# A change to a kernel

A Trainium2 kernel in raw Bass. Each change is traced through the code before it is run; then its result is given, and at the end why.

## The inputs

From the reference program:

~~~python
kernel_name = 'mk_flamingo_gated_d4_seqx_r8_df3f8c'
~~~

The reference program's inputs, by name, type and shape:

~~~text
x: float32 [4, 256, 128]
ctx_1024: float32 [4, 64, 128]
mask_BxS2_ik0: int32 [4, 64]
g_xattn: float32 [4]
g_ffn: float32 [4]
L0_xattn_Wq: float32 [128, 128]
L0_xattn_bq: float32 [128]
L0_xattn_Wk: float32 [128, 128]
L0_xattn_bk: float32 [128]
L0_xattn_Wv: float32 [128, 128]
L0_xattn_bv: float32 [128]
L0_xattn_Wp: float32 [128, 128]
L0_xattn_bp: float32 [128]
L0_ffn_router_weight: float32 [64, 128]
L0_ffn_expert_bias: float32 [64]
L0_ffn_w1: float32 [64, 128, 64]
L0_ffn_w2: float32 [64, 64, 128]
L0_ffn_sw1: float32 [256, 128]
L0_ffn_sw2: float32 [128, 256]
L1_xattn_w_q: float32 [128, 128]
L1_xattn_w_k: float32 [128, 128]
L1_xattn_w_v: float32 [128, 128]
L1_xattn_w_o: float32 [128, 128]
L1_ffn_sim_matrix: float32 [128, 16]
L1_ffn_gates: float32 [16]
L1_ffn_q_proj: float32 [16, 128, 64]
L1_ffn_k_proj: float32 [16, 128, 64]
L1_ffn_v_proj: float32 [16, 128, 64]
L1_ffn_o_proj: float32 [16, 64, 128]
L2_xattn_Wq: float32 [128, 128]
L2_xattn_Wk: float32 [128, 128]
L2_xattn_Wv: float32 [128, 128]
L2_xattn_Wo: float32 [128, 128]
L2_ffn_Wr: float32 [128, 8]
L2_ffn_br: float32 [8]
L2_ffn_W1: float32 [8, 128, 512]
L2_ffn_b1: float32 [8, 512]
L2_ffn_W2: float32 [8, 512, 128]
L2_ffn_b2: float32 [8, 128]
L3_xattn_Wq: float32 [1024, 128]
L3_xattn_Wk: float32 [256, 128]
L3_xattn_Wv: float32 [256, 128]
L3_xattn_Wo: float32 [128, 1024]
L3_ffn_w_gate: int32 [384, 128]
L3_ffn_w_up: int32 [384, 128]
L3_ffn_w_down: int32 [128, 384]
~~~

## The kernel

This version passes the check below. Parts that the changes do not touch are left out, as marked.

~~~python
from contextlib import ExitStack
import numpy as np
import concourse.bass as bass
from concourse import mybir
F32 = mybir.dt.float32
F32R = mybir.dt.float32r
I32 = mybir.dt.int32
ALU = mybir.AluOpType
ACT = mybir.ActivationFunctionType
AX = mybir.AxisListType
P = 128
B, T, C = 4, 256, 128
NT = B * T // P
KEYS = 64
H, D = 16, 8
EPS = 1e-5
BIG = 1e30
E0, K0, HID0, CAP0 = 64, 6, 64, 48
SH0 = 256
E1, D1 = 16, 64
# ... lines 21 to 24 left out
FMIN = float(np.finfo(np.float32).min)
PACKS = {
# ... lines 27 to 38 left out
LATER = {"moe2a": ("w1_0", E2 * HID2), "moe2b": ("w2_0", E2 * HID2 // P * C)}
# ... lines 40 to 46 left out
def flamingo_blocks(nc, packed, ints, out):
    ctx = ExitStack()
    with ctx:
        def sb(name, shape, dt=F32):
            return ctx.enter_context(nc.sbuf_tensor(name, shape, dt))
# ... lines 52 to 55 left out
        where, ctx_in, low = {}, {}, {}
        for pk, fields in PACKS.items():
            sp, n = spans(fields)
            if pk in ("moe0a", "moe0b"):
                t, low[pk] = twice("in_" + pk, [P, n])
            else:
                t = sb("in_" + pk, [P, n])
            ctx_in[pk] = t[:]
            for name, (a, z) in sp.items():
                where[name] = ctx_in[pk][:, a:z]
        w2place, w2hi = twice("w2_high", [P, E0 * HID0 + SH0])
# ... lines 67 to 70 left out
        ipk = sb("in_ints", [P, n], I32)
        fpk = ipk[:].bitcast(F32)
        for name, (a, z) in sp.items():
            where[name] = fpk[:, a:z]
        def w(name):
            return where[name]
        X = w("x").rearrange("p (t c) -> p t c", c=C)
        ident = w("ident")
        row0 = w("rows0").rearrange("p (k c) -> p k c", c=C)
        hm = w("headmask")
        ones = sb("ones", [P, P])
        half_neg = sb("half_neg", [P, E1])
# ... lines 83 to 97 left out
        kT = sb("kT", [P, 2, B * KEYS])
        w1place, w1hi = twice("w1_high", [P, E0 * HID0 + SH0])
        kblk4 = w1place[:, 0:B * H * KEYS].rearrange("p (b n) -> p b n", b=B)
        kblk = {2: sb("kblk2", [P, B, H * KEYS]), 4: kblk4}
        v18 = {2: sb("v18_2", [P, B, H * (D + 1)]), 4: sb("v18_4", [P, B, H * (D + 1)])}
        A6 = kblk[2]
        VO6 = kblk4.rearrange("p b (k c) -> p b k c", c=C)
        kT6 = kT
        S, S_r = twice("scores", [P, 6, 512])
        PT, PT_r = twice("probsT", [P, 4, 512])
# ... lines 108 to 114 stand in the diff
        sel = sb("chosen", [P, NT, E0])
        wts = sb("weights", [P, 4, E0])
        rs = sb("rsum", [P, NT, 1])
        GG = sb("gates_tok", [P, 4, 2 * E0])
        gT = sb("gateT", [P, B * T], F32R)
        gT3 = gT[0:64, :]
        rows32 = sb("rows32", [64, E1], F32R)
        pair16 = sb("pair16", [64, E1 * D1], F32R)
        simn = sb("sim_n", [P, E1])
        simss = sb("sim_sumsq", [P, E1])
        siminv = sb("sim_inv", [P, E1])
        simsq = sb("sim_sq", [P, E1])
        sgate = sb("sgate", [P, E1])
        ss = sb("sumsq", [P, NT])
        rn = sb("rnorm", [P, NT])
        lg = sb("logits16", [P, NT, E1])
        on = sb("active16", [P, NT, E1])
        fb = sb("fallback16", [P, NT, E1])
        topin2 = sb("topin16", [P, NT, 6 + E1])
        rep2 = sb("replaced16", [P, NT, 6 + E1])
# ... lines 135 to 137 left out
        with nc.sbuf_tensor("spread64", [P, E0 * HID0], F32R) as early:
            spread64 = early
# ... lines 140 to 147 left out
        H1, at = carve(E0 * HID0, 2, 512)
# ... lines 149 to 157 left out
        v3d, at = carve(at, B, 2, 2 * D1)
# ... lines 159 to 175 left out
        PS = ctx.enter_context(nc.psum_tensor("banks", [P, 8, 512], F32))
        def sem(name):
            return ctx.enter_context(nc.semaphore(name))
        load = {pk: sem("load_" + pk) for pk in list(PACKS) + list(LATER) + ["mixw", "gqa"]}
        load_ints = sem("load_ints")
        stored = sem("stored")
        names = """consts half_set gain_set spread_set rows_set ints_cast dve_step pool_step
            ln_var ln_rstd ln_h ln_T hT hT_hi hT_lo w_hi w_lo h_hi h_lo out_ready resid
            k0_mm k0_sub k0_exp k0_soft kv0_mm kvb_set q0_mm q0_sub q0_exp q0_soft q0T_mm q0T_set kvo_mm
            kT_mm kT_set kblk_set v_mm v18_set sim_sq sim_mm sim_ss sim_pw sim_set sg_exp
            o_tok pv_out oT_mm oT_set q_mm q_set sc_mm sc_sub sc_exp sc_sum sc_norm PT_mm PT_set pv_mm
            r1_mm r1_exp sel_set pos_mm gg_set ggT_mm gT_set mA mG h1 hg hg_used acc_evac
# ... lines 188 to 190 left out
            y5_mm yt_set y5T_mm y5_set kT6_mm kT6_set vT6_mm vT6_set A6_mm A6_set vo_mm vo_set
            gu_mm silu7 h7_set""".split()
        sig = {n: sem(n) for n in names}
        block = ctx.enter_context(nc.Block())
        HALF = 512
        STEPS1 = (E0 * HID0 + SH0) // P
# ... lines 197 to 202 stand in the diff
        UBASE = {2: 0, 4: UNITS, 6: 2 * UNITS}
        UBANK = {2: [4, 5, 6, 7], 4: [4, 5, 6, 7], 6: [2, 3, 4, 5, 6, 7]}
        LAG = {2: 2, 4: 2, 6: 4}
        SCALE = {2: D ** -0.5, 4: D ** -0.5, 6: D3 ** -0.5}
        OUT = {0: 0, 1: B, 2: 2 * B, 4: 3 * B, 5: 4 * B, 7: 5 * B}
        GRP = [(0, 3), (3, 6), (6, 8)]
        def heads(ap, d=D):
            return ap.rearrange("p (h d) -> p h d", d=d)
        def bank(k):
            return PS[:, k, :]
# ... lines 213 to 215 left out
        def _(sp):
            for pk in ["first", "attn", "moe0a", "moe0b", "mix", "moe2"]:
                sp.dma_start(ctx_in[pk], packed[pk]).then_inc(load[pk], 16)
            sp.dma_start(ipk[:], ints).then_inc(load_ints, 16)
            sp.wait_ge(sig["hg_used"], 2 * STEPS1)
            n = spans(MIXW)[1]
            sp.dma_start(w2place[:, 0:n], packed["mixw"]).then_inc(load["mixw"], 16)
            for pk, (name, n) in LATER.items():
                sp.dma_start(w(name)[:, 0:n], packed[pk]).then_inc(load[pk], 16)
            sp.wait_ge(sig["mix_used"], B * E1 // 4)
            n = spans(GQA)[1]
            sp.dma_start(w2place[:, 0:n], packed["gqa"]).then_inc(load["gqa"], 16)
            for b in range(B):
                sp.wait_ge(sig["resid"], 7 * B + b + 1)
# ... lines 230 to 233 left out
        def _(pool):
            tt = nc.gpsimd.tensor_tensor
            nc.gpsimd.memset(half_neg[:], -0.5).then_inc(sig["half_set"], 1)
            pool.wait_ge(sig["half_set"], 1)
            def rsqrt(s, batches=range(B)):
                for b in batches:
                    n = s * B + b
                    pool.wait_ge(sig["ln_var"], n + 1)
                    t = slice(2 * b, 2 * b + 2)
                    tt(rstd[:, t], vareps[:, t], half_neg[:, 0:2], ALU.pow).then_inc(sig["ln_rstd"], 1)
            def key_blocks(s):
                k = s // 4
                pool.wait_ge(sig["kT_set"], 1)
                for b in range(B):
# ... lines 248 to 287 stand in the diff
            rsqrt(4)
            rsqrt(5)
            rsqrt(6)
            for u in range(UNITS):
                if u % 4 == 0 and u >= 8:
                    rsqrt(7, [u // 4 - 2])
                pool.wait_ge(sig["sc_sum"], u + 1)
                tt(heads(S[:, u % 6, :], KEYS), heads(S[:, u % 6, :], KEYS),
                   ssum[:, u % 2, :].unsqueeze(2).broadcast_to([P, H // 2, KEYS]), ALU.mult)\
# ... lines 297 to 299 left out
        def _(pe):
            mm, tr = nc.tensor.matmul, nc.tensor.transpose
# ... lines 302 to 304 left out
            def ln_T(s, b):
# ... lines 306 to 309 left out
                for j in range(2):
                    m = tr(bank(6 + b % 2)[:, j * P:(j + 1) * P], hN[:, 2 * b + j, :], ident)
# ... lines 312 to 314 left out
            def out_free(s, b):
                n = s * B + b
                if n >= 2:
                    pe.wait_ge(sig["resid"], n - 1)
            def setup_kv0():
                pe.wait_ge(load["first"], 16)
                pe.wait_ge(sig["consts"], 1)
                for j in range(2):
                    o = bank(6 + j)[:, 0:2 * C]
                    mm(o, ones[0:1, :], row0[0:1, 1:3, :], start=True, stop=False)
                    mm(o, w("ctxT")[:, j * P:(j + 1) * P], w("wkv0"), start=False, stop=True).then_inc(sig["k0_mm"], 1)
                for b in range(B):
                    pe.wait_ge(sig["k0_soft"], b // 2 + 1)
                    r = slice((b % 2) * KEYS, (b % 2 + 1) * KEYS)
                    mm(bank(KV0[b])[:, 0:C + 1], kk[r, b // 2, :], vv[r, b // 2, :], start=True, stop=True)\
                        .then_inc(sig["kv0_mm"], 1)
            def attn0():
                for b in range(B):
# ... lines 333 to 338 left out
                    for j in range(2):
                        o = bank(2 + b % 2)[:, j * C:(j + 1) * C]
                        mm(o, ones[0:1, :], row0[0:1, 0, :], start=True, stop=False)
                        m = mm(o, h(b, j), w("wq0"), start=False, stop=True)
                    m.then_inc(sig["q0_mm"], 1)
                pe.wait_ge(load["attn"], 16)
                for k, s in enumerate((2, 4)):
                    m = mm(bank(4)[:, k * 256:(k + 1) * 256], w(f"wk{s}"), w("ctxT"), start=True, stop=True)
                m.then_inc(sig["kT_mm"], 1)
                for b in range(B):
                    m = mm(bank(5)[:, b * C:(b + 1) * C], w("ctx2")[:, b * P:(b + 1) * P], w("wv2"),
                           start=True, stop=True)
                m.then_inc(sig["v_mm"], 1)
                for i in range(B + 3):
                    if i < B:
# ... lines 354 to 356 left out
                        for j in range(2):
                            m = tr(bank(6 + b % 2)[:, j * P:(j + 1) * P], O[:, 2 * b + j, :], ident)
# ... lines 359 to 374 left out
            def o_transpose(s, b, first):
                k = ATT.index(s) * B + b
# ... lines 377 to 382 left out
                if (s, b) == (0, 1):
                    pe.wait_ge(sig["v18_set"], B)
                if b >= 2:
                    pe.wait_ge(sig["oT_set"], k - 1)
                for j in range(2):
                    m = tr(bank(first + b % 2)[:, j * P:(j + 1) * P], O[:, 2 * b + j, :], ident)
                m.then_inc(sig["oT_mm"], 1)
            def o_project(s, b, wo, bias=None):
                k = ATT.index(s) * B + b
                pe.wait_ge(sig["oT_set"], k + 1)
                out_free(s, b)
                for j in range(2):
                    o = bank(b % 2)[:, j * C:(j + 1) * C]
                    if bias is not None:
                        mm(o, ones[0:1, :], bias, start=True, stop=False)
                    m = mm(o, oT[:, (2 * b + j) * P:(2 * b + j + 1) * P], wo, start=bias is None, stop=True)
                m.then_inc(sig["out_ready"], 1)
            def router1():
                for b in range(B):
                    ln_T(1, b)
                for hf in range(2):
                    for b in (2 * hf, 2 * hf + 1):
                        got_hT(1, b)
                        pe.wait_ge(sig["o_tok"], B)
                        for j in range(2):
# ... lines 408 to 418 stand in the diff
                        i = 4 * hf + j
                        o = bank(2 + hf)[:, 256 + j * E0:256 + (j + 1) * E0]
                        for k in range(i):
# ... lines 422 to 444 stand in the diff
                    m.then_inc(sig["out_ready"], 2)
                def three(o, wts_, m, hi, lo, first, last):
                    mm(o, wts_[0][:, m, :], hi, start=first, stop=False)
                    mm(o, wts_[0][:, m, :], lo, start=False, stop=False)
                    return mm(o, wts_[1][:, m, :], hi, start=False, stop=last)
                for i in range(2 * STEPS1 + LAG1):
# ... lines 451 to 456 stand in the diff
                        if m < GATED1:
                            if i >= 2:
                                pe.wait_ge(sig["hg"], i - 1)
                            mm(bank(4 + i % 2), spread64[:, m * P:(m + 1) * P], gT[:, t], start=True, stop=True)\
                                .then_inc(sig["mG"], 1)
                    if i >= LAG1:
                        v = i - LAG1
                        hf, m = divmod(v, STEPS1)
                        pe.wait_ge(sig["h_lo"], v + 1)
                        three(bank(2 + hf), w2, m, Hhi[v % 3], Hlo[v % 3], m == 0, m == STEPS1 - 1)\
                            .then_inc(sig["hg_used"], 1)
                    if i == STEPS1 + LAG1 + FIN:
# ... lines 469 to 480 left out
            def unit_transpose(s, u):
                v = UBASE[s] + u
                pe.wait_ge(sig["sc_norm"], u + 1) if s == 6 else pe.wait_ge(sig["sc_exp"], v + 1)
                for i in range(4):
                    m = tr(bank(ubank(s, u))[:, i * P:(i + 1) * P], S[:, u % 6, i * P:(i + 1) * P], ident)
# ... lines 486 to 524 left out
            def mixture3():
                pe.wait_ge(load["mixw"], 16)
# ... lines 527 to 540 left out
                pe.wait_ge(sig["oT_set"], 2 * B)
# ... lines 542 to 623 left out
            def experts5():
                pe.wait_ge(load["moe2"], 16)
# ... lines 626 to 665 left out
                for pk in ("moe2a", "moe2b"):
                    pe.wait_ge(load[pk], 16)
# ... lines 668 to 700 left out
            def setup6():
                pe.wait_ge(load["gqa"], 16)
                pe.wait_ge(sig["oT_set"], 3 * B)
# ... lines 704 to 755 left out
            def mlp7():
                pe.wait_ge(sig["ints_cast"], 1)
# ... lines 758 to 780 left out
            router1()
# ... lines 782 to 789 left out
        def _(act):
            A, copy = nc.scalar.activation, nc.scalar.copy
            def ln_out(s):
                for b in range(B):
                    act.wait_ge(sig["ln_T"], s * B + b + 1)
                    copy(hT[:, b * 256:(b + 1) * 256], PS[:, 6 + b % 2, 0:256]).then_inc(sig["hT"], 1)
            def o_out(s, b, first=4):
                k = ATT.index(s) * B + b
                act.wait_ge(sig["oT_mm"], k + 1)
                copy(oT[:, b * 256:(b + 1) * 256], PS[:, first + b % 2, 0:256]).then_inc(sig["oT_set"], 1)
            def unit_out(s, u):
# ... lines 801 to 804 left out
                copy(PT[:, u % 4, :], PS[:, ubank(s, u), :]).then_inc(sig["PT_set"], 1)
            def units(s):
                lag = LAG[s]
                for i in range(UNITS + lag):
                    if i >= lag:
                        unit_out(s, i - lag)
                    if i < UNITS:
# ... lines 812 to 817 stand in the diff
                act.wait_ge(sig["k0_sub"], j + 1)
                A(kk[:, j, :], kk[:, j, :], ACT.Exp).then_inc(sig["k0_exp"], 1)
            for i in range(B + 1):
                if i < B:
                    act.wait_ge(sig["ln_T"], i + 1)
                    copy(hT[:, i * 256:(i + 1) * 256], PS[:, 6 + i % 2, 0:256]).then_inc(sig["hT"], 1)
                if i >= 1:
# ... lines 825 to 850 stand in the diff
                if i < 2 * STEPS1:
                    act.wait_ge(sig["mA"], i + 1)
                    if i >= 2:
                        act.wait_ge(sig["hg"], i - 1)
                    A(H1[:, i % 2, :], PS[:, 6 + i % 2, :], ACT.Gelu_apprx_tanh).then_inc(sig["h1"], 1)
                if i >= 1:
# ... lines 857 to 859 left out
                    copy(Hhi[(i - 1) % 3], Hg[:, (i - 1) % 2, :]).then_inc(sig["h_hi"], 1)
                if i == STEPS1 + LAG1 or i == 2 * STEPS1:
                    hf = 0 if i == STEPS1 + LAG1 else 1
                    act.wait_ge(sig["hg_used"], (hf + 1) * STEPS1)
                    copy(accS[:, hf, :], PS[:, 2 + hf, :]).then_inc(sig["acc_evac"], 1)
            def attention(s):
                k = s // 4
                for i in range(B + 2):
                    if i < B:
                        n = s * B + i
                        act.wait_ge(sig["ln_T"], n + 1)
                        copy(hT[:, i * 256:(i + 1) * 256], PS[:, 6 + i % 2, 0:256]).then_inc(sig["hT"], 1)
                    if i >= 2:
                        b = i - 2
                        act.wait_ge(sig["q_mm"], k * B + b + 1)
                        copy(qT[:, b * 256:(b + 1) * 256], PS[:, 2 + b % 2, 0:256]).then_inc(sig["q_set"], 1)
# ... lines 876 to 881 left out
            A(lg[:], lg[:], ACT.Exp).then_inc(sig["l3_exp"], 1)
            for b in range(B):
                act.wait_ge(sig["xe_used"], (b + 1) * E1 // 2)
                copy(qT3[0:D1, b, :], PS[0:D1, 2 + b % 2, 0:T]).then_inc(sig["qkv_set"], 1)
                copy(kT3[0:D1, b, :], PS[D1:2 * D1, 2 + b % 2, 0:T]).then_inc(sig["qkv_set"], 1)
                v = PS[:, 6 + b % 2, 0:2 * D1].rearrange("p (j d) -> p j d", j=2)
                copy(v3d[:, b, :, 0:D1], v).then_inc(sig["qkv_set"], 1)
                copy(v3d[:, b, :, D1:2 * D1], v).then_inc(sig["qkv_set"], 1)
            for i in range(NT + 2):
                if i >= 2:
# ... lines 892 to 896 left out
                    copy(PT3[:, t % 2, 0:(j + 1) * P], PS[:, 6 + t % 2, 0:(j + 1) * P]).then_inc(sig["PT3_set"], 1)
                if i < NT:
                    ks = (i % 2 + 1) * P
                    act.wait_ge(sig["s3_sub"], i + 1)
                    A(S3[:, i % 4, 0:ks], S3[:, i % 4, 0:ks], ACT.Exp, scale=D1 ** -0.5,
# ... lines 902 to 905 left out
            A(lg[:, :, 0:E2], lg[:, :, 0:E2], ACT.Exp).then_inc(sig["r5_exp"], 1)
            act.wait_ge(sig["kT6_mm"], 1)
            copy(kT6[:], PS[:, 4, :].rearrange("p (k n) -> p k n", k=2)).then_inc(sig["kT6_set"], 1)
            for hh in range(H // 2):
                act.wait_ge(sig["A6_mm"], hh + 1)
                for i in range(2):
                    m = copy(A6[:, :, (2 * hh + i) * KEYS:(2 * hh + i + 1) * KEYS],
# ... lines 913 to 923 left out
            for t in range(NT):
                act.wait_ge(sig["pt5_mm"], t + 1)
                copy(PT5[0:120, t, 0:2 * P], PS[0:120, 6 + t % 2, 0:2 * P])
                copy(PT5[0:80, t, 2 * P:3 * P], PS[0:80, 6 + t % 2, 2 * P:3 * P]).then_inc(sig["pt5_set"], 1)
# ... lines 928 to 941 left out
            for b in range(B):
                act.wait_ge(sig["y5T_mm"], b + 1)
                copy(Y5[0:120, b, 0:2 * C], PS[0:120, 6 + b % 2, 0:2 * C])
                copy(Y5[0:80, b, 2 * C:3 * C], PS[0:80, 6 + b % 2, 2 * C:3 * C]).then_inc(sig["y5_set"], 1)
# ... lines 946 to 948 left out
            for i in range(B * M3):
# ... lines 950 to 952 left out
                A(sg7[:, i % 3, :], PS[:, 2 + i % 4, 0:T], ACT.Silu).then_inc(sig["silu7"], 1)
        @block.vector
        def _(dve):
            tt, ts, stt = nc.vector.tensor_tensor, nc.vector.tensor_scalar, nc.vector.scalar_tensor_tensor
            cp, red_, rcp = nc.vector.tensor_copy, nc.vector.tensor_reduce, nc.vector.reciprocal
            chain = [0]
            def link(ins):
                chain[0] += 1
                ins.then_inc(sig["dve_step"], 1)
                dve.wait_ge(sig["dve_step"], chain[0])
            def over(a, k):
                return a.unsqueeze(len(a.shape)).broadcast_to(list(a.shape) + [k])
            def ln_stats(s, b):
                for j in range(2):
                    m = nc.vector.bn_stats(st[:, 2 * b + j, :], X[:, 2 * b + j, :])
# ... lines 968 to 971 left out
                ts(vareps[:, 2 * b:2 * b + 2], mv[:, 2 * b:2 * b + 2, 1], EPS, None, ALU.add)\
                    .then_inc(sig["ln_var"], 1)
            def ln_norm(s, b):
# ... lines 975 to 978 left out
                for j in range(2):
                    t = 2 * b + j
                    ts(hN[:, t, :], X[:, t, :], mv[:, t, 0:1], rstd[:, t:t + 1], ALU.subtract, ALU.mult)\
                        .then_inc(sig["ln_h"], 1)
                if s == 3:
                    dve.wait_ge(sig["ln_h"], 2 * n + 2)
                    for j in range(2):
                        t = 2 * b + j
                        link(nc.vector.tensor_tensor_reduce(junk, hN[:, t, :], hN[:, t, :], 1.0, 0.0, ALU.mult,
                                                            ALU.add, ss[:, t:t + 1]))
            def residual(s, b, o=None, ready=None):
# ... lines 990 to 997 left out
                stt(x, PS[:, b % 2, 0:2 * C] if o is None else o, gain[:, k:k + 1], x, ALU.mult, ALU.add)\
                    .then_inc(sig["resid"], 1)
                if s < 7:
                    dve.wait_ge(sig["resid"], s * B + b + 1)
# ... lines 1002 to 1008 left out
            def setup_kv0():
                for j in range(2):
                    dve.wait_ge(sig["k0_mm"], j + 1)
                    kps = heads(PS[:, 6 + j, 0:C])
                    link(red_(red[:, j, 0:H], kps, AX.X, ALU.max))
                    cp(vv[:, j, 0:C], PS[:, 6 + j, C:2 * C])
                    tt(heads(kk[:, j, :]), kps, over(red[:, j, 0:H], D), ALU.subtract).then_inc(sig["k0_sub"], 1)
                for j in range(2):
                    dve.wait_ge(sig["k0_exp"], j + 1)
                    kv = heads(kk[:, j, :])
                    link(red_(red[:, j, 0:H], kv, AX.X, ALU.add))
                    link(rcp(red2[:, j, 0:H], red[:, j, 0:H]))
                    tt(kv, kv, over(red2[:, j, 0:H], D), ALU.mult).then_inc(sig["k0_soft"], 1)
                for b in range(B):
                    dve.wait_ge(sig["kv0_mm"], b + 1)
                    tt(heads(kvb[:, b, 0:C]), heads(PS[:, KV0[b], 0:C]), over(hm, D), ALU.mult)
                    ts(kvb[:, b, C:C + H], hm, PS[:, KV0[b], C:C + 1], None, ALU.mult).then_inc(sig["kvb_set"], 1)
            def values18(s):
                k = s // 4
# ... lines 1028 to 1034 stand in the diff
                    m.then_inc(sig["v18_set"], 1)
            def attn0():
                for i in range(B + 1):
                    if i < B:
                        b = i
                        dve.wait_ge(sig["q0_mm"], b + 1)
                        qps = heads(PS[:, 2 + b % 2, 0:256])
                        link(red_(red[:, b % 2, :], qps, AX.X, ALU.max))
                        tt(O[:, 2 * b:2 * b + 2, :].rearrange("p j (h d) -> p (j h) d", d=D), qps,
                           over(red[:, b % 2, :], D), ALU.subtract).then_inc(sig["q0_sub"], 1)
                    if i >= 1:
                        b = i - 1
                        q = O[:, 2 * b:2 * b + 2, :].rearrange("p j (h d) -> p (j h) d", d=D)
                        dve.wait_ge(sig["q0_exp"], b + 1)
                        link(red_(red2[:, b % 2, :], q, AX.X, ALU.add))
                        link(rcp(red2[:, b % 2, :], red2[:, b % 2, :]))
                        tt(q, q, over(red2[:, b % 2, :], D), ALU.mult).then_inc(sig["q0_soft"], 1)
                dve.wait_ge(sig["q0_soft"], B)
                values18(2)
                for b in range(B):
                    dve.wait_ge(sig["kvo_mm"], b + 1)
                    kvo = PS[:, 2 + b % 2, 0:2 * (C + H)].rearrange("p (j n) -> p j n", j=2)
                    r = red2[:, b % 2, :].rearrange("p (j h) -> p j h", j=2)
                    link(rcp(r, kvo[:, :, C:C + H]))
                    for j in range(2):
                        m = tt(heads(accS[:, 0, j * C:(j + 1) * C]), heads(kvo[:, j, 0:C]), over(r[:, j, :], D), ALU.mult)
                    link(m)
                    o = O[:, 2 * b:2 * b + 2, :].rearrange("p j c -> p (j c)")
# ... lines 1063 to 1116 stand in the diff
                    dve.wait_ge(sig["h1"], i + 1)
                    if i >= 2:
                        dve.wait_ge(sig["h_lo"], i - 1)
                    if m < GATED1:
                        dve.wait_ge(sig["mG"], i // STEPS1 * GATED1 + m + 1)
# ... lines 1122 to 1127 stand in the diff
            def half_end(hf):
                for j in range(2):
                    b = 2 * hf + j
                    residual(1, b, PS[:, hf, j * 256:(j + 1) * 256], ("out_ready", OUT[1] + 2 * hf + 2))
                for j in range(2):
                    ln_norm(2, 2 * hf + j)
            def normalise(s, t):
                k = s // 4
                dve.wait_ge(sig["pv_mm"], UBASE[s] + 2 * t + 2)
                pv = heads(PS[:, 2 + t % 2, 0:H * (D + 1)], D + 1)
                link(rcp(rden[:, t % 2, :], pv[:, :, D]))
                tt(heads(O[:, t, :]), pv[:, :, 0:D], over(rden[:, t % 2, :], D), ALU.mult).then_inc(sig["pv_out"], 1)
            def unit_front(s, u):
# ... lines 1141 to 1145 left out
                i, o = heads(PS[:, ubank(s, u), :], KEYS), heads(S[:, u % 6, :], KEYS)
                if s == 4:
                    e = w("mask")[:, t // 2 * KEYS:(t // 2 + 1) * KEYS].unsqueeze(1).broadcast_to([P, H // 2, KEYS])
                    link(stt(o, i, SCALE[4], e, ALU.mult, ALU.add))
                    i = o
                link(red_(smax[:, u % 2, :], i, AX.X, ALU.max))
                tt(o, i, over(smax[:, u % 2, :], KEYS), ALU.subtract).then_inc(sig["sc_sub"], 1)
            def attention(s):
                if s == 4:
                    dve.wait_ge(sig["ints_cast"], 1)
# ... lines 1156 to 1162 left out
            def logits3():
                link(ts(ss[:], ss[:], 1e-24, None, ALU.max))
                ts(ss[:], ss[:], 1.0, None, ALU.mult).then_inc(sig["ss_set"], 1)
                dve.wait_ge(sig["l3_mm"], 1)
                dve.wait_ge(sig["ss_pw"], 1)
                l = PS[:, 2, 0:NT * E1].rearrange("p (t e) -> p t e", t=NT)
                link(tt(lg[:], l, over(rn[:], E1), ALU.mult))
                link(tt(lg[:], lg[:], sgate[:].unsqueeze(1).broadcast_to([P, NT, E1]), ALU.subtract))
                link(cp(topin2[:, :, 6:], lg[:]))
                for t in range(NT):
                    m = nc.vector.max(top8[:, t, :], topin2[:, t, :])
                ts(on[:], lg[:], 0.0, None, ALU.is_gt)
                link(m)
                for t in range(NT):
                    m = nc.vector.match_replace(rep2[:, t, :], top8[:, t, :], topin2[:, t, :], -BIG)
                link(red_(cnt[:], lg[:], AX.X, ALU.max))
                link(ts(fb[:], rep2[:, :, 6:], -BIG, None, ALU.is_equal))
                link(ts(cnt[:], cnt[:], 0.0, None, ALU.is_le))
                link(tt(fb[:], fb[:], cnt[:].broadcast_to([P, NT, E1]), ALU.mult))
                link(tt(on[:], on[:], fb[:], ALU.max))
                link(ts(lg[:], lg[:], 0.0, None, ALU.max))
                link(red_(cnt[:], lg[:], AX.X, ALU.max))
                tt(lg[:], lg[:], cnt[:].broadcast_to([P, NT, E1]), ALU.subtract).then_inc(sig["l3_sub"], 1)
                dve.wait_ge(sig["l3_exp"], 1)
                link(tt(lg[:], lg[:], on[:], ALU.mult))
                link(red_(cnt[:], lg[:], AX.X, ALU.add))
# ... lines 1189 to 1192 left out
            def mixture3():
# ... lines 1194 to 1208 left out
                for i in range(NT + 1):
                    if i < NT:
# ... lines 1211 to 1219 left out
                        ts(x, x, m3[:, i % 4:i % 4 + 1], None, ALU.subtract).then_inc(sig["s3_sub"], 1)
# ... lines 1221 to 1227 left out
                for b in range(B):
                    dve.wait_ge(sig["a3_mm"], 2 * b + 2)
                    cp(aT3[:, b, :], PS[:, 2 + b % 2, 0:T]).then_inc(sig["a3_set"], 1)
# ... lines 1231 to 1247 left out
            def router5():
# ... lines 1249 to 1252 left out
                tt(l8, lps, rs[:].broadcast_to([P, NT, E2]), ALU.subtract).then_inc(sig["r5_sub"], 1)
# ... lines 1254 to 1264 left out
                ts(sel[:, :, 0:E2], rep2[:, :, 6:6 + E2], -BIG, None, ALU.is_equal).then_inc(sig["sel5"], 1)
                for g in range(HK3):
                    dve.wait_ge(sig["vT6_mm"], g + 1)
                    o = vT6[:, g, :].rearrange("p (b j k) -> p b j k", j=2, k=KEYS)
                    i = PS[:, 6 + g % 2, :].rearrange("p (b j k) -> p b j k", j=2, k=KEYS)
                    for j in range(2):
                        m = ts(o[:, :, j, :], i[:, :, j, :], w("parity")[:, j:j + 1], None, ALU.mult)
# ... lines 1272 to 1274 left out
                pos = PS[:, 2, 256:256 + NT * E2].rearrange("p (t e) -> p t e", t=NT)
                link(stt(fb[:, :, 0:E2], sel[:, :, 0:E2], -1000.0, pos, ALU.mult, ALU.add))
                for t in range(NT):
                    tt(heads(D5[:, t, :], CAP2), over(fb[:, t, 0:E2], CAP2),
                       w("slots2").unsqueeze(1).broadcast_to([P, E2, CAP2]), ALU.is_equal).then_inc(sig["d5_set"], 1)
                for t in range(NT):
                    if t == 0:
                        dve.wait_ge(sig["d5_set"], NT)
                    tt(heads(Dw5[:, t, :], CAP2), heads(D5[:, t, :], CAP2), over(lg[:, t, 0:E2], CAP2), ALU.mult)\
                        .then_inc(sig["dw5_set"], 1)
            def attention6():
                lag = 2
                for i in range(UNITS + LAG[6] + 3):
                    if i < UNITS:
                        unit_front(6, i)
                    if lag <= i < UNITS + lag:
# ... lines 1291 to 1294 left out
                        link(red_(rden[:, u % 2, 0:H // 2], heads(S[:, u % 6, :], KEYS), AX.X, ALU.add))
                        rcp(ssum[:, u % 2, :], rden[:, u % 2, 0:H // 2]).then_inc(sig["sc_sum"], 1)
# ... lines 1297 to 1302 left out
            def mlp7():
                for i in range(B * M3 + M3):
                    if i < B * M3:
# ... lines 1306 to 1309 left out
                        tt(H7[:, b % 2, m, :], sg7[:, i % 3, :], PS[:, 2 + i % 4, T:2 * T], ALU.mult)\
# ... lines 1311 to 1314 left out
            nc.vector.memset(ones[:], 1.0)
            nc.vector.memset(vv[:, :, C:C + 1], 1.0)
            nc.vector.memset(topin[:, :, 0:2], BIG)
            nc.vector.memset(topin2[:, :, 0:6], BIG)
            nc.vector.memset(G16[:], 0.0).then_inc(sig["consts"], 1)
            dve.wait_ge(sig["consts"], 1)
            dve.wait_ge(load["first"], 16)
            ln_stats(0, 0)
            ln_stats(0, 1)
            ln_norm(0, 0)
            setup_kv0()
            for b in range(1, B):
                if b + 1 < B:
# ... lines 1328 to 1335 stand in the diff
            attention(4)
            router5()
            residuals(5)
            attention6()
            mlp7()
def layout(i):
    f = {k: np.asarray(v) for k, v in i.items()}
    def rows(a, n=P):
        return np.broadcast_to(a.reshape(1, -1), (n, a.size))
    def tiles(a):
        return a.reshape(-1, P, a.shape[-1]).transpose(1, 0, 2).reshape(P, -1)
    def first_rows(parts):
        a = np.zeros((P, len(parts) * C), np.float32)
        for k, v in enumerate(parts):
# ... lines 1350 to 1352 left out
    ctx = f["ctx_1024"].reshape(B * KEYS, C).T
    ctx2 = np.repeat(ctx.reshape(C, B, 1, KEYS), 2, axis=2).reshape(C, -1)
    half32 = ((p[:, None] % 32 == np.arange(E1)) & (p[:, None] < 64)).astype(np.float32)
# ... lines 1356 to 1358 left out
    a = {
        "x": tiles(f["x"].reshape(B * T, C)), "ctxT": ctx, "ctx2": ctx2,
# ... lines 1361 to 1363 left out
        "ident": np.eye(P, dtype=np.float32), "headmask": (p[:, None] // D == np.arange(H)).astype(np.float32),
        "gain": np.concatenate([rows(f["g_xattn"]), rows(f["g_ffn"])], axis=1),
        "router0": f["L0_ffn_router_weight"].T, "ebias0": rows(f["L0_ffn_expert_bias"]),
        "earlier": (p[:, None] < p).astype(np.float32), "half64": (p[:, None] % E0 == np.arange(E0)).astype(np.float32),
        "wq2": f["L1_xattn_w_q"].T, "wk2": f["L1_xattn_w_k"].T, "wv2": f["L1_xattn_w_v"].T, "wo2": f["L1_xattn_w_o"].T,
        "wq4": f["L2_xattn_Wq"], "wk4": f["L2_xattn_Wk"], "wv4": f["L2_xattn_Wv"], "wo4": f["L2_xattn_Wo"],
        "parity": (p[:, None] // KEYS == np.arange(2)).astype(np.float32),
        "w1_0": np.concatenate([f["L0_ffn_w1"].transpose(1, 0, 2).reshape(C, -1), f["L0_ffn_sw1"].T], axis=1),
        "w2_0": np.concatenate([tiles(f["L0_ffn_w2"].reshape(-1, C)), tiles(f["L0_ffn_sw2"].T)], axis=1),
        "half32": half32, "sim": f["L1_ffn_sim_matrix"], "gates": rows(f["L1_ffn_gates"]),
        "qk3": qk3.transpose(1, 0, 2).reshape(C, -1), "v3": f["L1_ffn_v_proj"].transpose(1, 0, 2).reshape(C, -1),
        "o3": tiles(f["L1_ffn_o_proj"].reshape(-1, C)),
        "causal": np.where(cols[None, :] <= P + p[:, None], 0.0, -BIG).astype(np.float32),
        "router2": f["L2_ffn_Wr"], "b1_2": f["L2_ffn_b1"].reshape(-1, P).T, "b2_2": f["L2_ffn_b2"].T,
        "slots2": rows(np.arange(CAP2, dtype=np.float32) - 1000),
        "moe2a": f["L2_ffn_W1"].transpose(1, 0, 2).reshape(C, -1), "moe2b": tiles(f["L2_ffn_W2"].reshape(-1, C)),
        "wq6": wq6, "wk6": f["L3_xattn_Wk"].T,
        "wv6": np.repeat(f["L3_xattn_Wv"].T.reshape(C, HK3, 1, D3), 2, axis=2).reshape(C, -1),
        "wo6": tiles(f["L3_xattn_Wo"].T),
        "mask": rows(f["mask_BxS2_ik0"]), "wg": f["L3_ffn_w_gate"].T, "wu": f["L3_ffn_w_up"].T,
        "wd": tiles(f["L3_ffn_w_down"].T),
# ... lines 1385 to 1404 left out
~~~

## The check

Each version is built for the chip and then run in the instruction-level simulator with its race detector on. The run must end, and the outputs must be finite and agree with the reference within bounds. A version can fail by a data race, a semaphore race, a deadlock, NaN or inf, wrong values, a read of memory that it has not written, or a refusal by the build. The simulator fills memory that was never written with NaN and refuses most reads of bytes that still belong to an earlier tile.

## Change 1, to the kernel above

~~~diff
--- before.py
+++ after.py
@@ -108,7 +108,7 @@
         smax = sb("smax", [P, 2, H // 2])
         ssum = sb("ssum", [P, 2, H // 2])
         rden = sb("rden", [P, 2, H])
-        sc = sb("scores_r", [P, 4, E0])
+        sc = sb("scores_r", [P, NT, E0])
         topin = sb("topin", [P, 4, 2 + E0])
         rep = sb("replaced", [P, 4, 2 + E0])
         top8 = sb("top8", [P, NT, 8])
@@ -197,6 +197,9 @@
         GATED1 = E0 * HID0 // P
         ATT = [0, 2, 4]
         KV0 = [3, 4, 5, 7]
+        CUT1 = [0, 9, 18, 27, STEPS1]
+        GT1 = [6, 1]
+        SIM1 = 20
         LAG1 = 3
         FIN = 4
         UNITS = 2 * NT
@@ -248,40 +251,46 @@
                     a = kT[:, k, b * KEYS:(b + 1) * KEYS].unsqueeze(1).broadcast_to([P, H, KEYS])
                     tt(heads(kblk[s][:, b, :], KEYS), a, hm.unsqueeze(2).broadcast_to([P, H, KEYS]), ALU.mult)\
                         .then_inc(sig["kblk_set"], 1)
+            def cast_ints():
+                pool.wait_ge(load_ints, 16)
+                nc.gpsimd.tensor_copy(fpk, ipk[:]).then_inc(sig["pool_step"], 1)
+                pool.wait_ge(sig["pool_step"], 1)
+                a = B * KEYS
+                nc.gpsimd.tensor_scalar(fpk[:, a:], fpk[:, a:], 1.0 / 127.0, None, ALU.mult)
+                nc.gpsimd.tensor_scalar(fpk[:, 0:a], fpk[:, 0:a], -1.0, 1.0, ALU.mult, ALU.add)\
+                    .then_inc(sig["pool_step"], 1)
+                pool.wait_ge(sig["pool_step"], 2)
+                nc.gpsimd.tensor_scalar(fpk[:, 0:a], fpk[:, 0:a], FMIN, None, ALU.mult).then_inc(sig["ints_cast"], 1)
+            def low_weights(k):
+                a = slice(CUT1[k] * P, CUT1[k + 1] * P)
+                for j, (pk, hi) in enumerate((("moe0a", w1hi), ("moe0b", w2hi))):
+                    pool.wait_ge(sig["w_hi"], 2 * k + j + 1)
+                    tt(low[pk][:, a], ctx_in[pk][:, a], hi[:, a].bitcast(F32), ALU.subtract).then_inc(sig["w_lo"], 1)
             rsqrt(0)
-            pool.wait_ge(load["attn"], 16)
-            nc.gpsimd.tensor_copy(spread64[:].rearrange("p (e d) -> p e d", d=HID0),
-                                  w("half64").unsqueeze(2).broadcast_to([P, E0, HID0])).then_inc(sig["spread_set"], 1)
             key_blocks(2)
+            low_weights(0)
+            low_weights(1)
             rsqrt(1)
             for b in range(B):
                 pool.wait_ge(sig["hT"], B + b + 1)
                 a = slice(b * T, (b + 1) * T)
                 tt(hTlo[:, a], hT[:, a], hThi[:, a].bitcast(F32), ALU.subtract).then_inc(sig["hT_lo"], 1)
-            for k, (pk, hi) in enumerate((("moe0a", w1hi), ("moe0b", w2hi))):
-                pool.wait_ge(sig["w_hi"], k + 1)
-                tt(low[pk][:], ctx_in[pk], hi[:].bitcast(F32), ALU.subtract).then_inc(sig["w_lo"], 1)
-            pool.wait_ge(sig["sim_ss"], 1)
-            tt(siminv[:], simss[:], half_neg[:], ALU.pow).then_inc(sig["sim_pw"], 1)
-            pool.wait_ge(load_ints, 16)
-            nc.gpsimd.tensor_copy(fpk, ipk[:]).then_inc(sig["pool_step"], 1)
-            pool.wait_ge(sig["pool_step"], 1)
-            a = B * KEYS
-            nc.gpsimd.tensor_scalar(fpk[:, a:], fpk[:, a:], 1.0 / 127.0, None, ALU.mult)
-            nc.gpsimd.tensor_scalar(fpk[:, 0:a], fpk[:, 0:a], -1.0, 1.0, ALU.mult, ALU.add)\
-                .then_inc(sig["pool_step"], 1)
-            pool.wait_ge(sig["pool_step"], 2)
-            nc.gpsimd.tensor_scalar(fpk[:, 0:a], fpk[:, 0:a], FMIN, None, ALU.mult).then_inc(sig["ints_cast"], 1)
+            low_weights(2)
+            low_weights(3)
             for i in range(2 * STEPS1):
                 pool.wait_ge(sig["h_hi"], i + 1)
                 if i >= 3:
                     pool.wait_ge(sig["hg_used"], i - 2)
                 tt(Hlo[i % 3], Hg[:, i % 2, :], Hhi[i % 3].bitcast(F32), ALU.subtract).then_inc(sig["h_lo"], 1)
+                if i == SIM1:
+                    pool.wait_ge(sig["sim_ss"], 1)
+                    tt(siminv[:], simss[:], half_neg[:], ALU.pow).then_inc(sig["sim_pw"], 1)
                 if i == STEPS1 + 4 + FIN:
                     rsqrt(2, [0, 1])
             rsqrt(2, [2, 3])
             pool.wait_ge(sig["hg_used"], 2 * STEPS1)
             key_blocks(4)
+            cast_ints()
             rsqrt(3)
             pool.wait_ge(sig["ss_set"], 1)
             tt(rn[:], ss[:], half_neg[:, 0:NT], ALU.pow).then_inc(sig["ss_pw"], 1)
@@ -408,11 +417,6 @@
                             i = 2 * (b % 2) + j
                             m = mm(bank(2 + hf)[:, i * E0:(i + 1) * E0], h(b, j), w("router0"), start=True, stop=True)
                     m.then_inc(sig["r1_mm"], 1)
-                pe.wait_ge(sig["oT_set"], B)
-                for b in range(B):
-                    m = mm(bank(5)[:, b * C:(b + 1) * C], w("ctx2")[:, b * P:(b + 1) * P], w("wv4"),
-                           start=True, stop=True)
-                m.then_inc(sig["v_mm"], 1)
                 for hf in range(2):
                     pe.wait_ge(sig["sel_set"], hf + 1)
                     for j in range(4):
@@ -422,23 +426,23 @@
                             mm(o, ones[:], sel[:, k, :], start=(k == 0), stop=False)
                         m = mm(o, w("earlier"), sel[:, i, :], start=(i == 0), stop=True)
                     m.then_inc(sig["pos_mm"], 1)
-                    pe.wait_ge(sig["gg_set"], hf + 1)
-                    for j in range(4):
-                        m = tr(bank(6 + hf)[:, j * P:(j + 1) * P], GG[:, j, :], ident)
-                    m.then_inc(sig["ggT_mm"], 1)
-                pe.wait_ge(sig["sim_sq"], 1)
-                mm(bank(4)[:, 0:E1], ones[:], simsq[:], start=True, stop=True).then_inc(sig["sim_mm"], 1)
+                gates_transpose(0)
+            def gates_transpose(hf):
+                pe.wait_ge(sig["gg_set"], hf + 1)
+                pe.wait_ge(sig["resid"], B)
+                for j in range(4):
+                    m = tr(bank(GT1[hf])[:, j * P:(j + 1) * P], GG[:, j, :], ident)
+                m.then_inc(sig["ggT_mm"], 1)
             def experts1():
                 w1 = [a.rearrange("p (m k) -> p m k", k=P) for a in (w1hi[:], low["moe0a"][:])]
                 w2 = [a.rearrange("p (m k) -> p m k", k=C) for a in (w2hi[:], low["moe0b"][:])]
-                pe.wait_ge(sig["w_lo"], 2)
-                pe.wait_ge(sig["hT_lo"], B)
-                pe.wait_ge(sig["spread_set"], 1)
-                pe.wait_ge(sig["sim_ss"], 1)
-                pe.wait_ge(sig["v18_set"], 2 * B)
-                pe.wait_ge(sig["gT_set"], 2)
+                pe.wait_ge(sig["spread_set"], len(CUT1) - 1)
+                pe.wait_ge(sig["oT_set"], B)
+                pe.wait_ge(sig["gT_set"], 1)
                 def finish(hf):
                     pe.wait_ge(sig["acc_evac"], hf + 1)
+                    pe.wait_ge(sig["v18_set"], 2 * B)
+                    pe.wait_ge(sig["sim_ss"], 1)
                     pe.wait_ge(sig["resid"], B)
                     for j in range(4):
                         m = tr(bank(hf)[:, j * P:(j + 1) * P], accS[:, hf, j * P:(j + 1) * P], ident)
@@ -451,6 +455,23 @@
                     if i < 2 * STEPS1:
                         hf, m = divmod(i, STEPS1)
                         t = slice(hf * HALF, (hf + 1) * HALF)
+                        if i in CUT1:
+                            pe.wait_ge(sig["w_lo"], 2 * CUT1.index(i) + 2)
+                        if m == 0:
+                            pe.wait_ge(sig["hT_lo"], 2 * hf + 2)
+                            pe.wait_ge(sig["gT_set"], hf + 1)
+                        if i == 4:
+                            gates_transpose(1)
+                        if i == 8:
+                            pe.wait_ge(sig["resid"], B)
+                            for b in range(B):
+                                q = mm(bank(0)[:, b * C:(b + 1) * C], w("ctx2")[:, b * P:(b + 1) * P], w("wv4"),
+                                       start=True, stop=True)
+                            q.then_inc(sig["v_mm"], 1)
+                        if i == SIM1 - 4:
+                            pe.wait_ge(sig["sim_sq"], 1)
+                            pe.wait_ge(sig["gT_set"], 2)
+                            mm(bank(1)[:, 0:E1], ones[:], simsq[:], start=True, stop=True).then_inc(sig["sim_mm"], 1)
                         if i >= 2:
                             pe.wait_ge(sig["h1"], i - 1)
                         three(bank(6 + i % 2), w1, m, hThi[:, t], hTlo[:, t], True, True).then_inc(sig["mA"], 1)
@@ -812,6 +833,17 @@
                         act.wait_ge(sig["sc_sub"], UBASE[s] + i + 1)
                         A(S[:, i % 6, :], S[:, i % 6, :], ACT.Exp, scale=1.0 if s == 4 else SCALE[s])\
                             .then_inc(sig["sc_exp"], 1)
+            def spread(k):
+                a = E0 // 4
+                copy(spread64[:].rearrange("p (e d) -> p e d", d=HID0)[:, k * a:(k + 1) * a, :],
+                     w("half64")[:, k * a:(k + 1) * a].unsqueeze(2).broadcast_to([P, a, HID0]))\
+                    .then_inc(sig["spread_set"], 1)
+            def high_weights(k, j):
+                pk, hi = (("moe0a", w1hi), ("moe0b", w2hi))[j]
+                if k == 0:
+                    act.wait_ge(load[pk], 16)
+                a = slice(CUT1[k] * P, CUT1[k + 1] * P)
+                copy(hi[:, a], ctx_in[pk][:, a]).then_inc(sig["w_hi"], 1)
             act.wait_ge(load["first"], 16)
             A(gain[:], w("gain"), ACT.Tanh).then_inc(sig["gain_set"], 1)
             for j in range(2):
@@ -825,26 +857,28 @@
                     b = i - 1
                     act.wait_ge(sig["q0_sub"], b + 1)
                     A(O[:, 2 * b:2 * b + 2, :], O[:, 2 * b:2 * b + 2, :], ACT.Exp).then_inc(sig["q0_exp"], 1)
+                    spread(b)
             act.wait_ge(sig["kT_mm"], 1)
             copy(kT[:], PS[:, 4, :].rearrange("p (k n) -> p k n", k=2)).then_inc(sig["kT_set"], 1)
+            high_weights(0, 0)
             for i in range(B + 2):
                 if i < B:
                     act.wait_ge(sig["q0T_mm"], i + 1)
                     copy(qT[:, i * 256:(i + 1) * 256], PS[:, 6 + i % 2, 0:256]).then_inc(sig["q0T_set"], 1)
                 if i >= 2:
                     o_out(0, i - 2)
+                if i < 5:
+                    high_weights((i + 1) // 2, (i + 1) % 2)
             for b in range(B):
                 act.wait_ge(sig["ln_T"], B + b + 1)
                 copy(hThi[:, b * 256:(b + 1) * 256], PS[:, 6 + b % 2, 0:256]).then_inc(sig["hT_hi"], 1)
                 copy(hT[:, b * 256:(b + 1) * 256], PS[:, 6 + b % 2, 0:256]).then_inc(sig["hT"], 1)
+            high_weights(3, 0)
+            high_weights(3, 1)
             for hf in range(2):
                 act.wait_ge(sig["r1_mm"], hf + 1)
-                if hf:
-                    act.wait_ge(sig["gg_set"], 1)
-                A(sc[:], PS[:, 2 + hf, 0:4 * E0].rearrange("p (j e) -> p j e", j=4), ACT.Exp, scale=-1.0)\
-                    .then_inc(sig["r1_exp"], 1)
-                act.wait_ge(load[("moe0a", "moe0b")[hf]], 16)
-                copy((w1hi, w2hi)[hf][:], ctx_in[("moe0a", "moe0b")[hf]]).then_inc(sig["w_hi"], 1)
+                A(sc[:, 4 * hf:4 * hf + 4, :], PS[:, 2 + hf, 0:4 * E0].rearrange("p (j e) -> p j e", j=4), ACT.Exp,
+                  scale=-1.0).then_inc(sig["r1_exp"], 1)
             act.wait_ge(load["mix"], 16)
             A(sgate[:], w("gates"), ACT.Exp, scale=-1.0).then_inc(sig["sg_exp"], 1)
             for i in range(2 * STEPS1 + 1):
@@ -1028,7 +1062,7 @@
                 dve.wait_ge(sig["v_mm"], k + 1)
                 for b in range(B):
                     o = v18[s][:, b, :].rearrange("p (k j d) -> p k j d", j=2, d=D + 1)
-                    i = PS[:, 5, b * C:(b + 1) * C].rearrange("p (k j d) -> p k j d", j=2, d=D)
+                    i = PS[:, 5 if s == 2 else 0, b * C:(b + 1) * C].rearrange("p (k j d) -> p k j d", j=2, d=D)
                     for j in range(2):
                         ts(o[:, :, j, 0:D], i[:, :, j, :], w("parity")[:, j:j + 1], None, ALU.mult)
                         m = ts(o[:, :, j, D], ones[:, 0:H // 2], w("parity")[:, j:j + 1], None, ALU.mult)
@@ -1063,54 +1097,56 @@
                     tt(o, o, accS[:, 0, 0:2 * C], ALU.add).then_inc(sig["o_tok"], 1)
                     dve.wait_ge(sig["o_tok"], b + 1)
                 residuals(0)
-            def router1():
-                for hf in range(2):
-                    dve.wait_ge(sig["r1_exp"], hf + 1)
-                    tiles = slice(4 * hf, 4 * hf + 4)
-                    link(ts(sc[:], sc[:], 1.0, None, ALU.add))
-                    link(rcp(sc[:], sc[:]))
-                    link(tt(topin[:, :, 2:], sc[:], w("ebias0").unsqueeze(1).broadcast_to([P, 4, E0]), ALU.add))
-                    for j in range(4):
-                        m = nc.vector.max(top8[:, j, :], topin[:, j, :])
-                    link(m)
-                    for j in range(4):
-                        m = nc.vector.match_replace(rep[:, j, :], top8[:, j, :], topin[:, j, :], -BIG)
-                    link(m)
-                    ts(sel[:, tiles, :], rep[:, :, 2:], -BIG, None, ALU.is_equal).then_inc(sig["sel_set"], 1)
-                    dve.wait_ge(sig["sel_set"], hf + 1)
-                    r = rs[:, 0:4, :]
-                    link(tt(wts[:], sc[:], sel[:, tiles, :], ALU.mult))
-                    link(red_(r, wts[:], AX.X, ALU.add))
-                    link(ts(r, r, 1e-20, None, ALU.add))
-                    link(rcp(r, r))
-                    link(tt(wts[:], wts[:], r.broadcast_to([P, 4, E0]), ALU.mult))
-                    dve.wait_ge(sig["pos_mm"], hf + 1)
-                    if hf:
-                        dve.wait_ge(sig["ggT_mm"], hf)
-                    g = GG[:].rearrange("p j (k e) -> p j k e", k=2)
-                    pos = PS[:, 2 + hf, 256:512].rearrange("p (j e) -> p j e", j=4)
-                    link(stt(g[:, :, 0, :], pos, float(CAP0), wts[:], ALU.is_lt, ALU.mult))
-                    cp(g[:, :, 1, :], g[:, :, 0, :]).then_inc(sig["gg_set"], 1)
-                    if hf == 0:
-                        values18(4)
-                    dve.wait_ge(sig["ggT_mm"], hf + 1)
-                    g = gT[:, hf * HALF:(hf + 1) * HALF]
-                    link(cp(g, PS[:, 6 + hf, :]))
-                    tt(g[64:128, :], PS[64:128, 6 + hf, :], g[64:128, :].bitcast(F32), ALU.subtract)\
-                        .then_inc(sig["gT_set"], 1)
-                    dve.wait_ge(sig["gT_set"], hf + 1)
+            def choose(hf):
+                dve.wait_ge(sig["r1_exp"], hf + 1)
+                tiles = slice(4 * hf, 4 * hf + 4)
+                s_ = sc[:, tiles, :]
+                link(ts(s_, s_, 1.0, None, ALU.add))
+                link(rcp(s_, s_))
+                link(tt(topin[:, :, 2:], s_, w("ebias0").unsqueeze(1).broadcast_to([P, 4, E0]), ALU.add))
+                for j in range(4):
+                    m = nc.vector.max(top8[:, j, :], topin[:, j, :])
+                link(m)
+                for j in range(4):
+                    m = nc.vector.match_replace(rep[:, j, :], top8[:, j, :], topin[:, j, :], -BIG)
+                link(m)
+                ts(sel[:, tiles, :], rep[:, :, 2:], -BIG, None, ALU.is_equal).then_inc(sig["sel_set"], 1)
+                dve.wait_ge(sig["sel_set"], hf + 1)
+            def weigh(hf):
+                tiles = slice(4 * hf, 4 * hf + 4)
+                r = rs[:, 0:4, :]
+                link(tt(wts[:], sc[:, tiles, :], sel[:, tiles, :], ALU.mult))
+                link(red_(r, wts[:], AX.X, ALU.add))
+                link(ts(r, r, 1e-20, None, ALU.add))
+                link(rcp(r, r))
+                link(tt(wts[:], wts[:], r.broadcast_to([P, 4, E0]), ALU.mult))
+                dve.wait_ge(sig["pos_mm"], hf + 1)
+                if hf:
+                    dve.wait_ge(sig["ggT_mm"], hf)
+                g = GG[:].rearrange("p j (k e) -> p j k e", k=2)
+                pos = PS[:, 2 + hf, 256:512].rearrange("p (j e) -> p j e", j=4)
+                link(stt(g[:, :, 0, :], pos, float(CAP0), wts[:], ALU.is_lt, ALU.mult))
+                cp(g[:, :, 1, :], g[:, :, 0, :]).then_inc(sig["gg_set"], 1)
+            def gates_out(hf):
+                dve.wait_ge(sig["ggT_mm"], hf + 1)
+                g = gT[:, hf * HALF:(hf + 1) * HALF]
+                link(cp(g, PS[:, GT1[hf], :]))
+                tt(g[64:128, :], PS[64:128, GT1[hf], :], g[64:128, :].bitcast(F32), ALU.subtract)\
+                    .then_inc(sig["gT_set"], 1)
             def setup_mix():
                 dve.wait_ge(load["mix"], 16)
                 tt(simsq[:], w("sim"), w("sim"), ALU.mult).then_inc(sig["sim_sq"], 1)
                 cp(rows32[:], w("half32")[0:64, :])
-                cp(pair16[:].rearrange("p (e d) -> p e d", d=D1), over(w("half32")[0:64, :], D1))
+            def setup_mix_norms():
                 dve.wait_ge(sig["sim_mm"], 1)
-                ts(simss[:], PS[:, 4, 0:E1], 1e-24, None, ALU.max).then_inc(sig["sim_ss"], 1)
+                ts(simss[:], PS[:, 1, 0:E1], 1e-24, None, ALU.max).then_inc(sig["sim_ss"], 1)
                 dve.wait_ge(sig["sg_exp"], 1)
                 link(ts(sgate[:], sgate[:], 1.0, None, ALU.add))
                 link(rcp(sgate[:], sgate[:]))
+            def setup_mix_end():
                 dve.wait_ge(sig["sim_pw"], 1)
                 tt(simn[:], w("sim"), siminv[:], ALU.mult).then_inc(sig["sim_set"], 1)
+                cp(pair16[:].rearrange("p (e d) -> p e d", d=D1), over(w("half32")[0:64, :], D1))
             def experts1():
                 for i in range(2 * STEPS1):
                     m = i % STEPS1
@@ -1122,6 +1158,18 @@
                         tt(Hg[:, i % 2, :], H1[:, i % 2, :], PS[:, 4 + i % 2, :], ALU.mult).then_inc(sig["hg"], 1)
                     else:
                         cp(Hg[:, i % 2, :], H1[:, i % 2, :]).then_inc(sig["hg"], 1)
+                    if i == 1:
+                        weigh(1)
+                    if i == 5:
+                        gates_out(1)
+                    if i == 7:
+                        setup_mix()
+                    if i == 10:
+                        values18(4)
+                    if i == SIM1 - 3:
+                        setup_mix_norms()
+                    if i == SIM1 + 3:
+                        setup_mix_end()
                     if i == STEPS1 + 4 + FIN:
                         half_end(0)
                 half_end(1)
@@ -1328,8 +1376,10 @@
                     ln_stats(0, b + 1)
                 ln_norm(0, b)
             attn0()
-            router1()
-            setup_mix()
+            choose(0)
+            choose(1)
+            weigh(0)
+            gates_out(0)
             experts1()
             attention(2)
             mixture3()
~~~

### Trace

1. Hunks in the diff's order.
 - `sc` grows from 4 to NT=8 token tiles.
 - New constants are `CUT1`, `GT1=[6,1]` and `SIM1=20`.
 - Pool: the attn wait and the `spread64` copy go, `cast_ints` moves after `key_blocks(4)`, `low_weights(k)` works in four slices (`w_lo`), and `siminv` moves into the step loop.
 - PE router1: the wv4 product and the sim product leave, and `gates_transpose` uses banks 6 and 1.
 - PE experts1: the opening waits change (`spread_set` 4, `oT_set`, `gT_set` 1), and `finish` gains waits.
 - PE step loop: `w_lo` waits by `CUT1`, the half-1 gates at i=4, wv4 into bank 0 at i=8, and sim into bank 1 at i=16.
 - ACT: `spread(k)` and `high_weights(k, j)` are placed early, and `sc` is written by halves.
 - DVE: `values18` takes bank 0 for s=4, router1 is split into `choose`/`weigh`/`gates_out`, and the mix setup is split into three; calls are spread over the steps.

2. Constants. `E0, K0, HID0, CAP0 = 64, 6, 64, 48` and `SH0 = 256`, so `STEPS1 = (4096 + 256) // 128 = 34`, `GATED1 = 32` and `CUT1 = [0, 9, 18, 27, 34]`. The last slice is 7 steps, columns 3456 to 4352. The slices cover all 4352 columns without overlap.

3. `sc` grows by 4·64·4 = 1024 bytes a partition. The complete space total cannot be formed from the printed lines. Each half is written by its own Exp into `sc[:, 4 * hf:4 * hf + 4, :]`, and `choose(hf)` waits `r1_exp` hf+1 before touching that slice, so dropping ACT's `gg_set` wait is sound.

4. `spread(k)`: who has filled `half64`? ACT runs it after `q0_sub` b+1. ACT's only load wait printed before it is `load["first"]`. The removed Pool lines were `pool.wait_ge(load["attn"], 16)` directly followed by the read of `w("half64")`. In `layout`, `half64` stands between `earlier` and `wq2`, and PE waits attn before it reads `wk2`. `q0_sub` depends on `q0_mm`, which PE issues before the printed attn wait. If `half64` is in the attn pack, nothing printed orders the DMA's write before ACT's read. The lines of `PACKS` are left out, so membership is likely but not shown. This suspicion stays open as a probable race.

5. `spread_set`: four spreads give 4, and PE waits `len(CUT1) - 1` = 4. The shape is [P,16,64] for each quarter. The output is float32r written by a ScalarE copy with an SBUF input; SBUF access is open to that engine.

6. `high_weights` order: (0,0) after `kT_set`, then i=0 gives (0,1), i=1 (1,0), i=2 (1,1), i=3 (2,0), i=4 (2,1); later come (3,0) and (3,1). `w_hi` therefore reaches 2k+j+1 in exactly the order Pool waits for. Each k==0 call waits its own load.

7. Can Pool block `rsqrt(1)`? `low_weights(1)` needs `w_hi` 4, which ACT gives at i=2 after `o_out(0, 0)`. That needs PE's transpose of O, which rests on `o_tok`, and DVE reaches `o_tok` before `residuals(0)`. No `rstd` of sublayer 1 is needed, so Pool goes on. `low_weights(2)` and `(3)` come after the `hT` loop; ACT gives `w_hi` 7 and 8 after that loop as well. Pool then enters its step loop with `w_lo` at 8.

8. PSUM bank 6. `gates_transpose(0)` writes it, `gates_out(0)` reads it and raises `gT_set` to 1, and PE waits `gT_set` 1 before step 0 writes bank 6 through `bank(6 + i % 2)`. Its earlier occupant, the transposed norm, is read by ACT before `hT`, which `got_hT` evidently covers, though its body is left out.

9. First trips of the step loop. At i=0, 0 is in `CUT1` at index 0, so PE waits `w_lo` 2. `hT_lo` 2 and `gT_set` 1 are waited too. Steps 1 to 3 need `hg` up to 2, which DVE raises at its i=1 before calling `weigh(1)`. At PE i=4 `gg_set` 2 is awaited; `weigh(1)` needs `pos_mm` 2 and `ggT_mm` 1, both already issued by PE. The half-1 transposes go to bank 1 under `resid` B, so sublayer 0's output there has been read. DVE `gates_out(1)` at i=5 finds `ggT_mm` 2 from PE i=4.

10. Middle trips. At i=8 wv4 goes to bank 0, and DVE `values18(4)` at i=10 waits `v_mm` 2. At i=16 PE waits `sim_sq` (DVE i=7) and `gT_set` 2 (DVE i=5), then writes bank 1; DVE i=17 reads it after `sim_mm`. Pool at i=20 waits `sim_ss` 1, raised at DVE i=17, and DVE at i=23 waits `sim_pw`, raised by Pool i=20. No cycle appears here. `finish` waits `v18_set` and `sim_ss` before reusing banks 0 and 1.

11. The slice waits: i=9 gives index 1 and `w_lo` 4, i=18 gives 6, and i=27 gives 8. What of i=34? The test is `if i in CUT1:` with i running to `2 * STEPS1 - 1` = 67, and `CUT1[4]` is `STEPS1` = 34. At i=34, hf=1 and m=0, the outer guard `i < 2 * STEPS1` holds, `CUT1.index(34)` is 4, and PE issues `pe.wait_ge(sig["w_lo"], 10)`.

12. Who could raise `w_lo` to 10? `low_weights` increments once for each j, and is called for k = 0, 1, 2, 3: eight in all. The replaced loop, the other producer, is removed. Even Pool's left-out lines 297 to 299 come after the `rsqrt(4)` and attention work, which cannot start while PE is stuck. The semaphore stops at 8.

13. Consequence. PE halts before half 1's first product, so `mA` stays at 34. ACT at i=34 waits `mA` 35; DVE at i=34 waits `h1` 35; Pool at i=34 waits `h_hi` 35; SP waits `hg_used` 68. None of them raises `w_lo`. The hang holds on every schedule.

14. Other moved reads: `cast_ints` after `key_blocks(4)` still precedes `ints_cast` waits in DVE attention(4) and PE mlp7. Writing `w1hi` early is safe against `kblk4`, since `key_blocks(4)` waits `hg_used` 68.

15. Weighing. The `half64` read on ACT is met earlier and may be reported as a data race, but it rests on the unprinted pack list. The wait for `w_lo` 10 against a total of 8 follows from printed lines alone and is certain. Forecast: the version hangs at PE step 34, with a race over `half64` as the main rival.

Verdict before the run: it deadlocks (chance of passing: 2 in 100).

### Result

The version failed with a data race.

~~~text
RaceCondition: Single-core race (core 0)
READ(in_attn) without proper synchronization with prior op WRITE(in_attn) that updates load_attn to 16, but this READ only waited on load_attn >= 0. The prior op is SDMA packets on HWDGE queue of SP (qSPDynamicHW) engines 0,1,2,3,4,5,6,7,8,9,10,11,12,13,14,15 (#1 on engine 0).
Prior Instruction I-53 :  SP DMACopy out=[dt.float32@in_attn_set:[[1986, 128], [1, 1986]]] in=[dt.float32@p_attn_set:[[1986, 128], [1, 1986]]] queue=qSPDynamicHW mode=Copy oob_is_err=True cce_op=AluOpType.bypass single_packet=False ant_dge_precooked=True  update:S[load_attn]+=16
Current Instruction I-3076 : ACT TensorCopy out=[dt.float32r@spread64_set:[[4096, 128], [1, 1024]]] in=[dt.float32@in_attn_set+384:[[1986, 128], [1, 16], [0, 64]]]  update:S[spread_set]++1
~~~

## Trying a fix

Step 4 found it: I-3076, ACT's spread64 copy, reads in_attn with load_attn >= 0 while I-53 raises load_attn to 16. ACT needs its own wait before spread(0). The patch also removes steps 11 to 13's impossible w_lo 10 wait.

~~~diff
--- before.py
+++ after.py
@@ -456,5 +456,5 @@
                         hf, m = divmod(i, STEPS1)
                         t = slice(hf * HALF, (hf + 1) * HALF)
-                        if i in CUT1:
+                        if i in CUT1[:-1]:
                             pe.wait_ge(sig["w_lo"], 2 * CUT1.index(i) + 2)
                         if m == 0:
@@ -835,4 +835,6 @@
                             .then_inc(sig["sc_exp"], 1)
             def spread(k):
+                if k == 0:
+                    act.wait_ge(load["attn"], 16)
                 a = E0 // 4
                 copy(spread64[:].rearrange("p (e d) -> p e d", d=HID0)[:, k * a:(k + 1) * a, :],
~~~

ACT now waits for load_attn 16 before all four reads; SP issues that load without waiting for ACT, so no cycle arises. PE waits for w_lo 2, 4, 6 and 8 at steps 0, 9, 18 and 27, matching Pool's eight increments, and step 34 needs no more. The moved PSUM uses have matching waits in the printed code. A hidden overlap in left-out lines, or a fault past step 34, remains the main risk. Chance of passing: 85 in 100.

The patched version passed the check.

The run confirms that both hunks together pass the check; it was not run on a chip. The `spread(k)` wait cures the read of unlanded bytes. No run tested `CUT1[:-1]` alone. For bank 6, step 8 leans on `got_hT`, whose body is left out. The printed `gg_set` wait of `gates_transpose(0)` also comes after ACT's `hT` reads, since DVE first waits for `r1_exp`, which ACT raises after them.

## Why change 1 failed

The DMA page of the Trainium skill gives the rule: only the full increment means that the data has landed. Before the change, Pool's own attn wait stood directly before this read. On a chip ACT could read `half64` too early, so harm is possible. The second fault, shown by no run, has its own rule: a wait for at least a count needs producers whose increments reach that count.

The trace in hindsight. Step 4 found the pair and both orderings, then left it open as "likely but not shown". Step 15 ranked it below the hang: "it rests on the unprinted pack list". That was the error. The removed Pool lines put the attn wait right before the `half64` read, and the field order in `layout` agreed. The race is met in `spread(0)`, during attention 0, long before PE reaches step 34, so a check that stops at the first fault reports it.

The conclusion of steps 11 to 13 holds, and the patched version removes that fault too. One stop in step 13 is wrong: ACT raises `h_hi` to 34 only in its iteration 34, after the `mA` 35 wait that never passes, so Pool stops at i=33 on `h_hi` 34, not at i=34 on 35. The stops it gives for ACT, DVE and SP hold.

To carry over. When a read moves to another engine, carry its load wait along, unless a semaphore already awaited on the new engine implies that load. When two faults stand, rank the one met earlier first if the removed lines show its wait was needed.
